# A change to a kernel

A Trainium2 kernel in raw Bass. Each change is traced through the code before it is run; then its result is given, and at the end why.

## The inputs

From the reference program:

~~~python
kernel_name = 'mk_prb_d1_jaxref_r8_cf0fcd'
_drawn_inputs = setup_inputs
def setup_inputs(seed: int=0):
    np.random.seed(seed)
    _w = jnp.asarray
    def _L0_attn_setup():
        import jax, jax.numpy as jnp
        import numpy as np
        N_HEAD = 16
        NEG_INF = jnp.finfo(jnp.float32).min
        key = jax.random.key(seed)
        k1, k2, k3, k4 = jax.random.split(key, 4)
        B, T, C = (4, 256, 128)
        x = jax.random.normal(k1, (B, T, C), dtype=jnp.float32)
        w_attn = jax.random.normal(k2, (C, 3 * C), dtype=jnp.float32) * C ** (-0.5)
        w_proj = jax.random.normal(k3, (C, C), dtype=jnp.float32) * C ** (-0.5)
        decay_raw = jax.random.normal(k4, (N_HEAD,), dtype=jnp.float32)
        return {'x': x, 'w_attn': w_attn, 'w_proj': w_proj, 'decay_raw': decay_raw}
    _L0_attn_in = _L0_attn_setup()
    def _L0_ffn_setup():
        import jax, jax.numpy as jnp
        import numpy as np
        B, T, D = (2, 256, 128)
        E, DFF, TOPK = (8, 512, 2)
        TEMPERATURE = 1.0
        key = jax.random.key(seed)
        k_x, k_w1, k_w2, k_r = jax.random.split(key, 4)
        x = jax.random.normal(k_x, (B, T, D), dtype=jnp.float32)
        W1 = jax.random.normal(k_w1, (E, DFF, D), dtype=jnp.float32) * 0.02
        W2 = jax.random.normal(k_w2, (E, D, DFF), dtype=jnp.float32) * 0.02
        Wr = jax.random.normal(k_r, (E, D), dtype=jnp.float32) * 0.02
        return {'x': x, 'W1': W1, 'W2': W2, 'Wr': Wr}
    _L0_ffn_in = _L0_ffn_setup()
    _d = {'L0_attn_x': _L0_attn_in['x'], 'L0_attn_w_attn': _L0_attn_in['w_attn'], 'L0_attn_w_proj': _L0_attn_in['w_proj'], 'L0_attn_decay_raw': _L0_attn_in['decay_raw'], 'L0_ffn_W1': _L0_ffn_in['W1'], 'L0_ffn_W2': _L0_ffn_in['W2'], 'L0_ffn_Wr': _L0_ffn_in['Wr']}
    _x0 = _d['L0_attn_x']
    _d['L0_attn_x'] = jax.random.normal(jax.random.fold_in(jax.random.key(seed), 1), (8, 512, 128), dtype=_x0.dtype)
    del _x0
    return _d
def setup_inputs(seed=0):
    import zlib
    import numpy as np
    out = dict(_drawn_inputs(seed))
    spreads = {}
    factors = {}
    for name, (base, spread) in spreads.items():
        noise = np.random.default_rng([zlib.crc32(name.encode()), seed]).standard_normal(out[name].shape)
        drawn = base * np.exp(spread * noise) if base else spread * noise
        out[name] = jnp.asarray(drawn.astype(out[name].dtype))
    for name, factor in factors.items():
        out[name] = (out[name] * factor).astype(out[name].dtype)
    return out
~~~

## The kernel

This version passes the check below. Parts that the changes do not touch are left out, as marked.

~~~python
from contextlib import ExitStack
import concourse.bass as bass
from concourse import mybir
F32 = mybir.dt.float32
F32R = mybir.dt.float32r
I32 = mybir.dt.int32
U32 = mybir.dt.uint32
BF16 = mybir.dt.bfloat16
ALU = mybir.AluOpType
ACT = mybir.ActivationFunctionType
AX = mybir.AxisListType
P = 128
BATCH, SEQ, C = 8, 512, 128
HEADS = 16
HD = C // HEADS
QUADS = 4
QROWS = P // QUADS
GROUPS = HEADS // QUADS
NGROUP = BATCH * GROUPS
TILES = SEQ // P
NTILE = BATCH * TILES
EXPERTS, DFF = 8, 512
FT = DFF // P
EPS = 1e-5
SCALE = float(HD) ** -0.5
NEG = -3.0e38
KINDS = 6
HEAD_ROWS = KINDS * HD
STRIP = 2 * QROWS
UNITS = 10
P1_TILES = (((0, 3),), ((0, 2), (384, 0)), ((0, 1), (256, 1)), ((0, 3),), ((0, 2), (384, 0)))
DVE_BATCHES, POOL_BATCHES = (4, 5, 6, 7), (0, 1, 2, 3)
ROUTE = {2: {0: ("R1",), 1: ("R2",), 3: ("R3",)},
         3: {0: ("R4",), 1: ("R5",), 3: ("R6",)},
         4: {0: ("R7", "GX"), 1: ("CT",), 3: ("R8",)},
         5: {0: ("R9",), 3: ("R10",)},
         6: {0: ("R11",), 3: ("R12",)},
         7: {0: ("R13",), 3: ("R14",)},
         8: {0: ("R15",)},
         11: {0: ("R16",)},
         12: {0: ("R17",)}}
FIRST_SEND_SLOT = 8
ALL_UNITS = UNITS * NGROUP
TOPK = 2
EARLY = {0: {1: (("XB", 24), ("VL", 16), ("LN", 7)),
             2: (("XB", 28), ("VL", 20), ("LN", 8), ("LN", 9), ("CZ", 1)),
             3: (("VL", 24), ("LN", 10), ("LN", 11)),
             4: (("VL", 28), ("RT", 1)) + tuple(("LN", h) for h in range(12, 16)) + (("TL", 0), ("XN", 4), ("RO", 1)) + tuple(
                 (kind, b * GROUPS) for kind, b in (("VS", 4), ("VS", 5), ("VS", 6), ("VS", 7), ("XS", 2), ("XS", 3), ("XS", 4),
                                                    ("XS", 5), ("XS", 6), ("XS", 7)))},
         1: {2: tuple(("LC", b * GROUPS) for b in range(1, BATCH)) + (("CZ", 2),), 4: (("CZ", 3),)}}
FIRST_ROWS_SLOT, ROW_TILES = 1, 4
SENDS = (3, 3, 3, 4, 3, 3, 3, 4, 3, 3)
SECOND_PICK_SLOT = FIRST_SEND_SLOT + len(SENDS)
SLOTS = (BATCH * SEQ * TOPK + EXPERTS * (P - 1)) // P
RING = 8
ROWS_LAG = 2
ROW = C + 2
TOKEN_ROW = 1 + ROW
NOWHERE = 1 << 20
WIDE = C + EXPERTS
NORM_PARTS = (slice(0, TILES), slice(TILES, 4 * TILES), slice(4 * TILES, 6 * TILES), slice(6 * TILES, NTILE))
VCOL = HD + 1
PAIR = 2
VSTEP = PAIR * VCOL
VROW = HEADS * VSTEP + QROWS - VCOL
ACT_UNITS = (0, 1, 6, 7)
GROUPS_BY_POOL = 1
FILLS = 7
PICKS_STEP, GAP_STEP = 12, 13
TWO23 = 8388608.0
LAST_SLOT = NGROUP + 4
EXPERT_SLOT = NGROUP - 2
SUMS = {EXPERT_SLOT: ((0, 0, TOPK), (4, 0, 1)), EXPERT_SLOT + 1: ((1, 0, TOPK),),
        EXPERT_SLOT + 2: tuple((b, 0, TOPK) for b in (2, 3, 5, 6, 7))}
def score_place(tile, quad):
    pair, strip = quad // 2, quad % 2
    i = {3: 3 * pair, 2: 3 * pair + 1, 0: 3 * pair + 1, 1: 2}[tile]
    return 2 * i + strip, {3: 0, 2: 0, 0: 384, 1: pair * 256}[tile]
def act_units(c):
    return ACT_UNITS if c >= GROUPS_BY_POOL else ()
def pool_units(c):
    return tuple(u for u in range(UNITS) if u not in act_units(c))
def units_done(units, c, ready):
    return sum(len(units(k)) for k in range(c)) + sum(u < ready for u in units(c))
def probs_place(tile, quad):
    pair, strip = quad // 2, quad % 2
    if tile == 2:
        return 5 * pair + 4, strip * 256
    return 5 * pair + strip + (0 if tile == 0 else 2), 384 if tile == 3 else 0
def slot_steps(n):
    steps = []
    def step(kind, index, limit, *more):
        if 0 <= index < limit:
            steps.append((kind, index - n, *more))
    def per_batch(kind, phase):
        if (n - phase) % GROUPS == 0:
            b = (n - phase) // GROUPS
            if 0 <= b < BATCH and b >= {"XT": 2, "V": 1, "RB": 2, "XN": 2}.get(kind, 0 if kind in ("YT", "PJ") else 1):
                steps.append((kind, b * GROUPS - n))
    def route(i):
        for kind in ROUTE.get(n, {}).get(i, ()):
            steps.append((kind, 0))
    def p1(i):
        step("P1", n, NGROUP, i)
        route(i)
        steps.extend((kind, c - n, *more) for kind, c, *more in EARLY.get(n, {}).get(i, ()))
    if n > 0:
        step("KD", n + 1, NGROUP)
# ... lines 110 to 125 left out
    if n != 1:
        per_batch("KA", -3)
    per_batch("QA", -2)
    per_batch("VR", -2)
    per_batch("V", -1)
# ... lines 131 to 133 left out
    if n == 1:
        p1(0)
        p1(1)
        per_batch("KA", -3)
    step("PV", n - 2, NGROUP, 0)
    if n != NGROUP:
# ... lines 140 to 160 left out
    p1(4)
    per_batch("XN", -4)
    step("TE", n - 1, NGROUP, 6, 8)
    per_batch("KW", -3)
# ... lines 165 to 172 left out
    if TILES <= first < NTILE:
        steps.append(("NR", 0, first, min(NTILE, first + ROW_TILES)))
    if n == SECOND_PICK_SLOT:
        steps.append(("SR", 0))
    pick, k = divmod(n - FIRST_SEND_SLOT, len(SENDS))
    if 0 <= pick < TOPK:
        steps.append(("SC", 0, pick, sum(SENDS[:k]), sum(SENDS[:k + 1])))
    steps.extend(("PA", 0, *part) for part in SUMS.get(n, ()))
    if (n - 2) % PAIR == PAIR - 1:
        step("OT", n - 2, NGROUP)
    return steps
PROLOGUE = [
    ("BN", 0, 0, 0, 4), ("RS", 0), ("WU", 5), ("WC", 0), ("WU", 8), ("NX", 0), ("LN", 0), ("LN", 1), ("XB", 0), ("LN", 2),
    ("KA", 0), ("QA", 0), ("BN", 0, 1, 4, 16), ("RS", 1), ("XB", 4),
    ("KR", 0), ("QR", 0), ("KM", 0), ("QM", 0), ("KL", 0), ("QL", 0), ("LN", 3), ("CZ", 0),
    ("KW", 0, 0), ("QW", 0, 0), ("KD", 0), ("QD", 0),
    ("XB", 8), ("VL", 0), ("BN", 0, 2, 16, 20), ("XB", 12), ("VL", 4), ("RT", 0), ("BN", 0, 2, 20, 24), ("RS", 2), ("LN", 4),
    ("XB", 16), ("VL", 8), ("BN", 0, 3, 24, 32), ("RS", 3), ("LN", 5), ("XB", 20), ("VL", 12), ("LN", 6),
    ("RO", 0), ("KW", 0, 1), ("QW", 0, 1), ("RB", 4), ("KD", 1), ("QD", 1), ("VS", 4), ("VS", 8), ("VS", 12)]
MISC_KINDS = ("KA", "QA", "PJ", "CT")
def misc_uses():
    uses = {}
    for kind, d, *_ in PROLOGUE:
        if kind in MISC_KINDS:
            uses[kind, d] = len(uses)
    for n in range(LAST_SLOT):
        for kind, d, *_ in slot_steps(n):
            if kind in MISC_KINDS:
                uses[kind, n + d] = len(uses)
    return uses
MISC = misc_uses()
class At:
    def __init__(self, c):
        self.c = c
    def groups(self, per, more=0):
        return per * self.c + more
    def pairs(self, more=0):
        return self.c // PAIR + more
    def batches(self, per, more=0):
        return per * (self.c // GROUPS) + more
    def misc(self, kind, more=0):
        return MISC[kind, self.c] + more
    def misc_before(self, kind, groups, more=0):
        return MISC[kind, self.c - groups] + more
    @property
    def g(self):
        return self.c % GROUPS
    def ring(self, size):
        return self.c % size
    @property
    def parity(self):
        return self.c // GROUPS % 2
def run_prologue(steps):
    for kind, d, *more in PROLOGUE:
        if kind in steps:
            steps[kind](At(d), *more)
def run_slots(steps):
    for n in range(LAST_SLOT):
        for kind, d, *more in slot_steps(n):
            if kind in steps:
                steps[kind](At(n + d), *more)
def build(nc, x_in, w_attn, w_proj, decay_raw, w1t, w2t, out):
    with ExitStack() as ctx:
        def sb(name, shape, dt=F32):
            return ctx.enter_context(nc.sbuf_tensor(name, shape, dt))
        def sem(name):
            return ctx.enter_context(nc.semaphore(name))
        xt_dram = nc.dram_tensor("xt_dram", (BATCH - 2, P, SEQ), F32).ap()
        rstd_dram = nc.dram_tensor("rstd_dram", (NTILE, P), F32).ap()
        v_dram = nc.dram_tensor("v_dram", (BATCH - 1, P, TILES * WIDE), F32).ap()
        rows_dram = nc.dram_tensor("rows_dram", (SLOTS * P, ROW), F32).ap()
        k_dram, q_dram = (nc.dram_tensor(name, (2, HEADS * HEAD_ROWS, SEQ), BF16).ap() for name in ("k_dram", "q_dram"))
        picked_dram = nc.dram_tensor("picked_dram", (BATCH * SEQ * TOPK, C), F32).ap()
        ps1 = ctx.enter_context(nc.psum_tensor("ps1", [P, 4, 512], F32))
        psT = ctx.enter_context(nc.psum_tensor("psT", [P, 2, 512], F32))
        psO = ctx.enter_context(nc.psum_tensor("psO", [P, 512], F32))
        psM = ctx.enter_context(nc.psum_tensor("psM", [P, 512], F32))
        ident = sb("ident", [P, P])
        minus_half = sb("minus_half", [P, NTILE])
        w_qkv = sb("w_qkv", [P, 3 * C + EXPERTS])
        w_q = sb("w_q", [P, C])
        wo = sb("wo", [P, C])
# ... lines 255 to 292 left out
        ones, before = (sb(name, [P, P], BF16) for name in ("ones", "before"))
# ... lines 294 to 334 left out
        vo_free = sem("vo_free")
# ... lines 336 to 341 left out
        w_loaded = sem("w_loaded")
        less_act = sem("less_act")
        pool_consts = sem("pool_consts")
        w_q_ready = sem("w_q_ready")
# ... lines 346 to 355 left out
        centred_copied = sem("centred_copied")
# ... lines 357 to 363 left out
        misc_full = sem("misc_full")
# ... lines 365 to 408 left out
        def xt_start(b):
            return xt[:, b, :] if b < 2 else xt_early[:, b - 2, :]
        def v_stage(b):
            first = 2 * TILES * TOKEN_ROW + (b - 1) * TILES * WIDE
            flat = (xn_all[:].rearrange("p t k -> p (t k)")[:, first:first + TILES * WIDE] if b < 6 else
                    o_q[:] if b == 6 else y_q[:])
            return flat.rearrange("p (t k) -> p t k", k=WIDE)
        def wait_staged(eng, b):
            eng.wait_ge(vo_free, b + 1)
            eng.wait_ge(vm_free, b + 1)
        def vl_banks(b):
            if b > 3:
                return psO, psM
            return (ps1[:, 0], ps1[:, 1]) if b % 2 == 0 else (psO, ps1[:, 3])
        def rstd_stage(n):
            return v_back[:].rearrange("p t k -> p (t k)")[0:NTILE // 2, n * P:(n + 1) * P]
        def wait_v_stored(eng, last):
            eng.wait_ge(v_stored[0], 16 * 5)
            if last:
                eng.wait_ge(v_stored[1], 16)
                eng.wait_ge(v_stored[2], 16)
        def first_half(half, first, end):
            return vl_banks(0)[half][:, 0:2 * WIDE].rearrange("p (t k) -> p t k", k=WIDE)[:, :, first:end]
        def first_logits(half):
            return logits[:].rearrange("p (t e) -> p t e", e=EXPERTS)[:, 2 * half:2 * half + 2, :]
        def xt_bank(b):
            return psM[:] if b == 0 else psT[:, b % 2]
        def parts_bank(kind, at):
            return ps1[:, 2] if kind == "QA" and at.c == 0 else psM[:]
        half, w2_rows = EXPERTS * DFF // 2, w2t.rearrange("e (f p) c -> p (e f) c", p=P)
        w2_parts = (
# ... lines 440 to 442 left out
            def step(at, b, first, end):
                if b not in batches:
                    return
                x, n = x_all[:, b * TILES:(b + 1) * TILES, :], batches.index(b)
                eng.wait_ge(picked_loaded[b], 16)
                if b < BATCH // 2:
                    eng.wait_ge(misc_free, MISC["PJ", b * GROUPS] + 1)
                by_pick = picked[b].rearrange("p (t k c) -> p t k c", k=TOPK, c=C)
                for k in range(first, end):
                    engine.tensor_tensor(x, x, by_pick[:, :, k, :], ALU.add).then_inc(summed, 1)
                    eng.wait_ge(summed, TOPK * n + k + 1)
            return step
        def wait_all_sent(eng):
            for j in range(RING):
                eng.wait_ge(y_sent[j], 16 * (SLOTS // RING + (j < SLOTS % RING)))
        def part_rows(dst, at, some):
            return dst[at.parity].rearrange("(r k) s -> r k s", k=KINDS)[some]
        def head_rows(at, first):
            if at.c > 0:
                return slice(0, P)
            return slice(0, QROWS) if first == 0 else slice(QROWS, P)
        with nc.Block() as block:
            @block.sync
            def _(sp):
                def x_rows(b):
                    return x_in[b].rearrange("(t p) c -> p t c", p=P)
                sp.dma_start(x_all[:, 0:TILES, :], x_rows(0)).then_inc(first_x_loaded, 16)
                sp.dma_start(decay_in[:], decay_raw.rearrange("(a h) -> a h", a=1).broadcast_to([P, HEADS])
                             ).then_inc(decay_loaded, 16)
                sp.dma_start(w_qkv[:], w_attn).then_inc(w_loaded, 16)
                for n, (first, end) in enumerate(((1, 4), (4, BATCH))):
                    sp.dma_start(x_all[:, first * TILES:end * TILES, :],
                                 x_in[first:end].rearrange("b (t p) c -> p (b t) c", p=P)).then_inc(x_loaded[n], 16)
                sp.dma_start(wo[:], w_proj).then_inc(consts_dma, 16)
                def fill_step(at, n):
                    if n == 0:
                        sp.wait_ge(slot_table, 2)
                    first, end = n * SLOTS // FILLS, (n + 1) * SLOTS // FILLS
                    sp.dma_start(rows_dram[first * P:end * P].rearrange("(s p) c -> p s c", p=P),
                                 empty_row.rearrange("p (s c) -> p s c", s=1).broadcast_to([P, end - first, ROW])
                                 ).then_inc(filled, 16)
                def xt_store(at):
                    b = at.c // GROUPS
                    sp.wait_ge(xt_copied, b + 1)
                    sp.dma_start(xt_dram[b - 2], xt_early[:, b - 2, :]).then_inc(xt_stored, 16)
                def values_store(at):
                    b = at.c // GROUPS
                    wait_staged(sp, b)
                    sp.dma_start(v_dram[b - 1], v_stage(b).rearrange("p t k -> p (t k)")
                                 ).then_inc(v_stored[max(0, b - 5)], 16)
                def rstd_store(at):
                    n = at.c
                    sp.wait_ge(rstd_copied, n + 1)
                    sp.dma_start(rstd_dram[n * NTILE // 2:(n + 1) * NTILE // 2], rstd_stage(n)).then_inc(rstd_stored, 16)
                def scales_load(at):
                    b = at.c // GROUPS
                    sp.wait_ge(rstd_stored, 16 if b < 4 else 32)
                    if b == 2:
                        sp.wait_ge(xt_scaled, 1)
# ... lines 502 to 506 left out
                def values_load(at):
                    if at.c == GROUPS:
                        wait_v_stored(sp, True)
                        sp.wait_ge(rstd_stored, 32)
                    else:
                        sp.wait_ge(values_ready, at.batches(1, -1))
                    sp.dma_start(v_back[:].rearrange("p t k -> p (t k)"),
                                 v_dram[bass.ds(at.batches(1, -1), 1)].rearrange("b p s -> p (b s)")
                                 ).then_inc(v_loaded, 16)
                def keys_write(at, part=1):
                    sp.wait_ge(misc_free, at.misc("KA", 1))
                    some = head_rows(at, part)
                    rows = part_rows(k_dram, at, some)
                    for first, n in ((0, 3), (3, 2), (5, 1)):
                        sp.dma_start(rows[:, first:first + n], k_parts[some, 0:n]
                                     ).then_inc(k_written if part else k_first, 16)
                def queries_write(at, part=1):
                    sp.wait_ge(misc_free, at.misc("QA", 1))
                    some = head_rows(at, part)
                    rows = part_rows(q_dram, at, some)
                    for part_no, (first, n) in enumerate(((0, 3), (3, 2), (5, 1))):
                        sp.dma_start(rows[:, first:first + n],
                                     q_parts[some, part_no:part_no + 1].broadcast_to([some.stop - some.start, n, SEQ])
                                     ).then_inc(q_written if part else q_first, 16)
                def rows_load(dst, src, at, loaded):
                    heads = src[at.parity].rearrange("(g a b r) s -> g b r a s", g=GROUPS, a=2, b=2)
                    for strip in range(2):
                        sp.dma_start(dst[strip * STRIP:strip * STRIP + HEAD_ROWS, at.ring(4)], heads[at.g, strip]
                                     ).then_inc(loaded[at.g], 16)
                def keys_load(at):
                    if at.c >= 4:
                        sp.wait_ge(p1_full, at.groups(UNITS, -3 * UNITS))
                    if at.c == 0:
                        sp.wait_ge(k_first, 48)
                    elif at.g == 0 or at.c == 1:
                        sp.wait_ge(k_written, at.batches(48, 48))
                    rows_load(k_rows, k_dram, at, k_loaded)
                def queries_load(at):
                    if at.c == 0:
                        sp.wait_ge(q_first, 48)
                    elif at.g == 0 or at.c == 1:
                        sp.wait_ge(q_written, at.batches(48, 48))
                    rows_load(q_rows, q_dram, at, q_loaded)
                def xt_step(at):
                    sp.wait_ge(xt_stored, 16 * (BATCH - 2))
                    sp.wait_ge(misc_free, at.misc_before("QA", GROUPS, 1))
                    sp.dma_start(xt[:, at.parity, :],
                                 xt_dram[bass.ds(at.batches(1, -2), 1)].rearrange("b p s -> p (b s)")
                                 ).then_inc(xt_loaded, 16)
# ... lines 556 to 558 left out
                def load_w1(s):
                    start = sp.value_load(expert_at[0:1, bass.ds(s, 1)], min_val=0, max_val=(EXPERTS - 1) * DFF)
                    sp.dma_start(slot_w1[s % RING], w1t[:, bass.ds(start, DFF)]).then_inc(w1_loaded[s % RING], 16)
                def load_rows(s):
                    sp.dma_start(slot_rows[s % RING], rows_dram[s * P:(s + 1) * P, :]
                                 ).then_inc(rows_loaded[s % RING], 16)
# ... lines 565 to 580 left out
                def picked_load(at):
                    wait_all_sent(sp)
                    for b in (4, 0, 5, 1, 2, 6, 3, 7):
                        sp.dma_start(picked[b], picked_dram.rearrange("(p b t k) c -> b p (t k c)", b=BATCH, t=TILES, k=TOPK)[b]
                                     ).then_inc(picked_loaded[b], 16)
                def next_loads(at, s):
                    if s + RING < SLOTS:
                        sp.wait_ge(up_full, s + 1)
                        load_w1(s + RING)
                    done = s - ROWS_LAG
                    if done >= 0 and done + RING < SLOTS:
                        sp.wait_ge(y_sent[done % RING], 16 * (done // RING + 1))
                        load_rows(done + RING)
# ... lines 594 to 611 left out
            def _(pool):
# ... lines 613 to 635 left out
                def rstd_step(at):
                    n = at.c
                    tiles = NORM_PARTS[n]
                    pool.wait_ge(var_ready, 3 * n + 3)
                    nc.gpsimd.tensor_tensor(rstd[:, tiles], var_eps[:, tiles], minus_half[:, tiles], ALU.pow
                                            ).then_inc(rstd_ready, 1)
                def rows_step(at, first, end):
                    if first == 2 * TILES:
                        pool.wait_ge(v_stored[0], 16 * 5)
                    for t in range(first, end):
                        nc.gpsimd.tensor_scalar(xn_all[:, t, 3:], x_all[:, t, :], mean[:, t:t + 1], rstd[:, t:t + 1],
                                                ALU.subtract, ALU.mult).then_inc(rows_normal, 1)
                def logits_step(at):
                    b = at.c // GROUPS
                    wait_staged(pool, b)
                    dst = logits[:].rearrange("p (t e) -> p t e", e=EXPERTS)[:, b * TILES:(b + 1) * TILES, :]
                    pool.wait_ge(rstd_ready, 2 if b < 4 else 3 if b < 6 else 4)
                    scale = rstd[:, b * TILES:(b + 1) * TILES].rearrange("p (t a) -> p t a", a=1)
                    nc.gpsimd.tensor_tensor(dst, v_stage(b)[:, :, C:], scale.broadcast_to([P, TILES, EXPERTS]), ALU.mult
                                            ).then_inc(logits_ready, 1)
                def causal_step(at):
                    g = at.c
                    pool.wait_ge(wdist_ready, (g + 1) * QUADS)
                    w = wdist[:, g * QUADS:(g + 1) * QUADS, SEQ - P:]
                    nc.gpsimd.affine_select(out=w, in_=w, compare_op=ALU.is_ge, fill=-NEG, base=0,
                                            pattern=[[0, QUADS], [-1, P]], channel_multiplier=1
                                            ).then_inc(wdist_causal, 1)
# ... lines 663 to 686 left out
                def slot_send(at, s):
                    pool.wait_ge(y_ready, s + 1)
                    nc.gpsimd.nop(nofuse=True)
                    nc.gpsimd.indirect_dma_start(
                        out=picked_dram, out_offset=bass.IndirectOffsetOnAxis(
                            ap=slot_rows[s % RING][:, 0:1].bitcast(U32), axis=0),
                        in_=slot_y[s % RING], in_offset=None, bounds_check=last_row, oob_is_err=False
                    ).then_inc(y_sent[s % RING], 16)
# ... lines 695 to 698 left out
            def _(act):
# ... lines 700 to 705 left out
                def ln_step(at):
                    h = at.c
                    if h == 0:
                        act.wait_ge(act_init, 3)
                        act.wait_ge(decay_ready, 1)
                    nc.scalar.activation(wdist[:, h, :], log_dist, ACT.Ln, bias=1.0, scale=decay[:, h:h + 1]
                                         ).then_inc(wdist_ready, 1)
                def xt_copy(at):
                    b = at.c // GROUPS
                    act.wait_ge(xt_full, b + 1)
                    nc.scalar.activation(xt_start(b), xt_bank(b), ACT.Copy).then_inc(xt_copied, 1)
                def wide_copy(at):
                    b = at.c // GROUPS
                    act.wait_ge(vl_full, b + 1)
                    if b == 0:
                        act.wait_ge(dve_init, 1)
                        nc.scalar.activation(value_cols[:, 0, 0:2, :, 0:HD], first_half(0, 0, C).rearrange(
                            "p t (h d) -> p t h d", d=HD), ACT.Copy)
                        nc.scalar.activation(first_logits(0), first_half(0, C, WIDE), ACT.Copy).then_inc(vo_free, 1)
                        return
                    nc.scalar.activation(v_stage(b)[:, 0:2, :],
                                         vl_banks(b)[0][:, 0:2 * WIDE].rearrange("p (t k) -> p t k", k=WIDE), ACT.Copy
                                         ).then_inc(vo_free, 1)
                def load_exp(at):
                    nc.scalar.activation(dec_exp[:], dec_abs[:], ACT.Exp, scale=-1.0)
                def rstd_copy(at):
                    act.wait_ge(rstd_turned, at.c + 1)
                    nc.scalar.activation(rstd_stage(at.c), psO[0:NTILE // 2, SEQ - P:], ACT.Copy).then_inc(rstd_copied, 1)
                def gap_step(at):
                    act.wait_ge(gates_step, GAP_STEP)
                    nc.scalar.activation(gap_exp, gap_exp, ACT.Exp).then_inc(gap_ready, 1)
                def counts_copy(at):
                    act.wait_ge(misc_full, at.misc("CT", 1))
                    nc.scalar.activation(counts[:].rearrange("p t e -> p (t e)"), psM[:, 0:(NTILE + 1) * EXPERTS], ACT.Copy
                                         ).then_inc(misc_free, 1)
                def less_act_step(at, units):
                    r = at.ring(2)
                    for u in units:
                        act.wait_ge(p1_free, at.groups(UNITS, u + 1))
                        part, pair = scores[:, r, u, :], u // (UNITS // 2)
                        quad = 2 * pair + u % 2
                        nc.scalar.activation(part, part, ACT.Identity, scale=-1.0,
                                             bias=row_max[:, r, TILES - 1, quad:quad + 1]).then_inc(less_act, 1)
                def hi_step(kind, parts, written, first_written):
                    def step(at):
                        act.wait_ge(misc_full, at.misc(kind, 1))
                        if at.c > 0:
                            act.wait_ge(written, at.batches(48))
                        if at.c == GROUPS:
                            act.wait_ge(first_written, 48)
                        nc.scalar.activation(parts[:, 0], parts_bank(kind, at), ACT.Copy).then_inc(hi_ready, 1)
                    return step
                def mid_step(kind, number, parts):
                    def step(at):
                        act.wait_ge(rest_ready, at.batches(2, number))
                        nc.scalar.activation(parts[:, 1], parts_bank(kind, at), ACT.Copy).then_inc(mid_ready, 1)
                    return step
# ... lines 763 to 785 left out
                def hidden_step(at, s):
                    s += 1
                    act.wait_ge(up_full, s + 1)
                    if s >= 2:
                        act.wait_ge(down_full, s - 1)
                    nc.scalar.activation(hidden_t[:, s % 2], ps1[:, s % 2], ACT.Silu).then_inc(hidden_ready, 1)
                parts = {"KA": hi_step("KA", k_parts, k_written, k_first), "KM": mid_step("KA", 1, k_parts),
                         "QA": hi_step("QA", q_parts, q_written, q_first), "QM": mid_step("QA", 2, q_parts),
                         "V": v_step, "TE": exp_step, "TL": load_exp, "RT": rstd_copy,
                         "XB": xt_copy, "VL": wide_copy, "LN": ln_step, "GX": gap_step, "CT": counts_copy,
                         "SA": less_act_step, "MI": lambda at: hidden_step(at, -1), "MU": hidden_step}
                run_prologue(parts)
                run_slots(parts)
            @block.vector
            def _(dve):
# ... lines 801 to 817 left out
                def norm_stats(at, n, first, end):
# ... lines 819 to 822 left out
                    if end < NORM_PARTS[n].stop:
                        return
                    last.then_inc(stats_ready, 1)
                    if n == 0:
                        dve.wait_ge(decay_loaded, 16)
                        v.tensor_scalar(dec_neg[:], decay_in[:], -1.0, None, ALU.mult).then_inc(row_masks_step, 1)
                        dve.wait_ge(row_masks_step, 1)
                        v.tensor_tensor(dec_abs[:], decay_in[:], dec_neg[:], ALU.max).then_inc(dve_init, 1)
                    norm_sums(n)
                    if n == 0:
                        dve.wait_ge(ident_ready, 3)
                        v.tensor_scalar(dist, dist, 0.0, None, ALU.max).then_inc(dve_init, 1)
                        scaled_weights()
                        dve.wait_ge(dve_init, 1)
                        v.memset(value_cols[:, :, :, :, HD:], 1.0).then_inc(w_q_ready, 1)
                        dve.wait_ge(act_init, 2)
                        v.scalar_tensor_tensor(out=decay[:], in0=decay_in[:], scalar=0.0, in1=dec_log[:],
                                               op0=ALU.max, op1=ALU.add).then_inc(decay_ready, 1)
                def scaled_weights():
                    dve.wait_ge(centred_full, 1)
                    v.tensor_scalar(w_q[:], ps1[:, 0, 0:C], SCALE, None, ALU.mult).then_inc(w_q_ready, 1)
                    v.tensor_copy(w_qkv[:, C:], ps1[:, 0, C:3 * C + EXPERTS]).then_inc(centred_copied, 1)
                def normalise(at):
                    dve.wait_ge(rstd_ready, 1)
                    for t in range(TILES):
                        last = v.tensor_scalar(xn_all[:, t, 3:], x_all[:, t, :], mean[:, t:t + 1],
                                               rstd[:, t:t + 1], ALU.subtract, ALU.mult)
                    last.then_inc(xn_ready, 1)
                def rest_step(kind, number, parts):
                    def step(at):
                        dve.wait_ge(hi_ready, at.batches(2, number))
                        bank = parts_bank(kind, at)
                        nc.vector.tensor_tensor(bank, bank, parts[:, 0], ALU.subtract).then_inc(rest_ready, 1)
                    return step
                def lo_step(kind, number, parts):
                    def step(at):
                        dve.wait_ge(mid_ready, at.batches(2, number))
                        nc.vector.tensor_tensor(parts[:, 2], parts_bank(kind, at), parts[:, 1], ALU.subtract
                                                ).then_inc(misc_free, 1)
                    return step
# ... lines 863 to 872 left out
                def scale_tokens(at):
                    b = at.c // GROUPS
                    dve.wait_ge(scales_loaded, 16 * b)
                    if b == 1:
                        dve.wait_ge(xt_copied, 2)
                        dve.wait_ge(vl_full, 2)
                    else:
                        dve.wait_ge(xt_loaded, 16 * (b - 1))
                    v.tensor_tensor(xt[:, at.parity, :], xt[:, at.parity, :], yt[:], ALU.mult).then_inc(xt_scaled, 1)
                number_parts = {"VL": wide_copy,
                                "KR": rest_step("KA", 1, k_parts), "KL": lo_step("KA", 1, k_parts),
                                "QR": rest_step("QA", 2, q_parts), "QL": lo_step("QA", 2, q_parts), "XN": scale_tokens}
                number_parts["BN"] = norm_stats
                run_prologue({**number_parts, "BN": norm_stats, "NX": normalise})
                done = [0]
                def step(instruction):
                    done[0] += 1
                    instruction.then_inc(gates_step, 1)
                    dve.wait_ge(gates_step, done[0])
                lg = logits[:].rearrange("p (t e) -> p t e", e=EXPERTS)
                def wide(t):
                    return t.rearrange("p (t a) -> p t a", a=1).broadcast_to([P, NTILE, EXPERTS])
                ranks = rank[:].rearrange("p (a e) -> p a e", a=1).broadcast_to([P, NTILE, EXPERTS])
                def best_of(src, top, pick):
                    step(v.tensor_reduce(top, src, AX.X, ALU.max))
                    step(v.tensor_tensor(pick[:], src, wide(top), ALU.is_equal))
                def best_rank(pick):
                    step(v.tensor_tensor(pick[:], pick[:], ranks, ALU.mult))
                    step(v.tensor_reduce(best, pick[:], AX.X, ALU.max))
                def first_best(pick):
                    step(v.tensor_tensor(pick[:], pick[:], wide(best), ALU.is_equal))
                def route_best1(at):
                    dve.wait_ge(logits_ready, BATCH - 1)
                    dve.wait_ge(vo_free, 1)
                    dve.wait_ge(vm_free, 1)
                    dve.wait_ge(ident_ready, 4)
                    best_of(lg, top1, pick1)
                def route_rank1(at):
                    best_rank(pick1)
                def route_pick1(at):
                    first_best(pick1)
                    step(v.scalar_tensor_tensor(out=masked[:], in0=pick1[:], scalar=NEG, in1=lg,
                                                op0=ALU.mult, op1=ALU.add))
                def route_best2(at):
                    best_of(masked[:], top2, pick2)
                def route_rank2(at):
                    best_rank(pick2)
                def route_pick2(at):
                    first_best(pick2)
                    step(v.tensor_tensor(picks[:], pick1[:], pick2[:], ALU.add))
                    assert done[0] == PICKS_STEP
                def route_gap(at):
                    step(v.tensor_tensor(gap_exp, top2, top1, ALU.subtract))
                    assert done[0] == GAP_STEP
                def route_gates(at):
                    dve.wait_ge(gap_ready, 1)
                    step(v.tensor_scalar(gate1[:], gap_exp, 1.0, None, ALU.add))
                    step(v.reciprocal(gate1[:], gate1[:]))
                    step(v.tensor_tensor(gate2[:], gate1[:], gap_exp, ALU.mult))
                def running_sum(a, b, d):
                    v.tensor_copy(b[:, 0:d], a[:, 0:d])
                    step(v.tensor_tensor(b[:, d:], a[:, d:], a[:, 0:EXPERTS - d], ALU.add))
                def route_slots(at):
                    dve.wait_ge(misc_free, MISC["CT", 4] + 1)
                    step(v.tensor_scalar(n_slots[:], counts[:, NTILE, :], 1.0 / P,
                                         (P - 1.0) / P - (P - 1.0) / (2 * P), ALU.mult, ALU.add))
                    step(v.tensor_scalar(n_slots[:], n_slots[:], TWO23, None, ALU.add))
                    step(v.tensor_scalar(n_slots[:], n_slots[:], TWO23, None, ALU.subtract))
                def route_ends(at):
                    running_sum(n_slots, ends_a, 1)
                    running_sum(ends_a, ends_b, 2)
                    running_sum(ends_b, ends_a, 4)
                def route_starts(at):
                    step(v.tensor_tensor(ends_b[:], ends_a[:], n_slots[:], ALU.subtract))
                    step(v.tensor_scalar(ends_b[:], ends_b[:], float(P), None, ALU.mult))
                def route_places(at):
                    step(v.tensor_tensor(places_f[:], counts[:, 0:NTILE, :],
                                         ends_b[:].rearrange("p (a e) -> p a e", a=1).broadcast_to([P, NTILE, EXPERTS]),
                                         ALU.add))
                def place_of(k, pick):
                    step(v.tensor_tensor(pick[:], pick[:], places_f[:], ALU.mult))
                    step(v.tensor_reduce(place, pick[:], AX.X, ALU.add))
                    step(v.tensor_copy(places[:, k, :], place))
                def route_place1(at):
                    place_of(0, pick1)
                def route_place2(at):
                    place_of(1, pick2)
                def set_rows(k, gate):
                    v.tensor_copy(xn_all[:, :, 0].bitcast(I32), places[:, k, :])
                    v.tensor_copy(xn_all[:, :, 1].bitcast(I32), row_ids[:, k, :])
                    v.tensor_copy(xn_all[:, :, 2], gate[:]).then_inc(rows_ready, 1)
                def route_first(at):
                    dve.wait_ge(slot_table, 5)
                    set_rows(0, gate1)
                def spread(t, axis, n):
                    return t.rearrange("p (a b) -> p a b", **{axis: 1}).broadcast_to([P, SLOTS, EXPERTS])
                def route_past(at):
                    step(v.tensor_tensor(past, spread(slot_no, "b", SLOTS), spread(ends_a[:], "a", EXPERTS), ALU.is_ge))
                    step(v.tensor_reduce(slot_expert, past, AX.X, ALU.add))
                def route_experts(at):
                    step(v.tensor_scalar(slot_expert, slot_expert, EXPERTS - 1.0, float(DFF), ALU.min, ALU.mult))
                    v.tensor_copy(expert_at[:], slot_expert).then_inc(slot_table, 1)
# ... lines 975 to 997 left out
                def send_second(at):
                    dve.wait_ge(rows_sent, 16 * NTILE)
                    set_rows(1, gate2)
# ... lines 1001 to 1030 left out
                def turn_back(at):
                    if at.c == NGROUP - GROUPS:
                        return
                    dve.wait_ge(y_scaled, at.batches(GROUPS // PAIR, GROUPS // PAIR))
                    v.transpose(yt[:], y_q[:, 0:SEQ]).then_inc(y_turned, 1)
# ... lines 1036 to 1048 left out
                def token_copy(s):
                    dve.wait_ge(slot_xt_full, s + 1)
                    v.tensor_copy(slot_xt[:, s % 2], ps1[:, 2 + s % 2, 0:P]).then_inc(slot_xt_ready, 1)
                def first_tokens(at):
                    token_copy(0)
                    token_copy(1)
                def next_tokens(at, s):
                    if s + 2 < SLOTS:
                        token_copy(s + 2)
                def slot_out(at, s):
                    dve.wait_ge(down_full, s + 1)
                    v.tensor_scalar(slot_y[s % RING], psT[:, s % 2, 0:C], slot_rows[s % RING][:, 1:2], None,
                                    ALU.mult).then_inc(y_ready, 1)
                run_slots({**number_parts, "P1": p1_step, "SR": send_second, "OT": turn_outputs, "YT": turn_back, "PJ": pj_step,
                           "R1": route_best1, "R2": route_rank1, "R3": route_pick1, "R4": route_best2,
                           "R5": route_rank2, "R6": route_pick2, "R7": route_gap, "R8": route_gates,
# ... lines 1065 to 1070 left out
            def _(pe):
                pe.wait_ge(ident_ready, 4)
                mm = nc.tensor.matmul
                def misc_use(at, kind):
                    if MISC[kind, at.c]:
                        pe.wait_ge(misc_free, at.misc(kind))
                def warm_up(at):
                    for _ in range(at.c):
                        mm(ps1[:, 3, 0:P], ident[:], ident[:], start=True, stop=True)
                def xt_turn(at):
                    b = at.c // GROUPS
                    if b == 0:
                        pe.wait_ge(xn_ready, 1)
                    else:
                        pe.wait_ge(x_loaded[b // TILES], 16)
                    if b >= 3:
                        pe.wait_ge(xt_copied, b - 1)
                    for t in range(TILES):
                        tile = xn_all[:, t, 3:] if b == 0 else x_all[:, b * TILES + t, :]
                        last = nc.tensor.transpose(xt_bank(b)[:, t * P:(t + 1) * P], tile, ident[:])
                    last.then_inc(xt_full, 1)
                def centre_weights(at):
                    pe.wait_ge(centre_ready, 1)
                    pe.wait_ge(w_loaded, 16)
                    mm(ps1[:, 0, 0:3 * C + EXPERTS], centre, w_qkv[:], start=True, stop=True).then_inc(centred_full, 1)
                def rstd_turn(at):
                    n = at.c
                    pe.wait_ge(rstd_ready, 4 if n else 2)
                    pe.wait_ge(vo_free, BATCH if n else 2)
                    nc.tensor.transpose(psO[0:NTILE // 2, SEQ - P:], rstd[:, n * NTILE // 2:(n + 1) * NTILE // 2], ident[:]
                                        ).then_inc(rstd_turned, 1)
                def wide_step(at):
                    b = at.c // GROUPS
                    pe.wait_ge(xt_copied, b + 1)
                    if b >= 2:
                        pe.wait_ge(vo_free, b - 1 if b < 4 else b)
                        pe.wait_ge(vm_free, b - 1 if b < 5 else b)
                    if b == 0:
                        pe.wait_ge(centred_copied, 1)
                    if b == 3:
                        pe.wait_ge(rstd_copied, 1)
                    if b == 4:
                        pe.wait_ge(misc_free, MISC["KA", 0] + 1)
                    for t in range(TILES):
                        bank = vl_banks(b)[t // 2]
                        last = mm(bank[:, t % 2 * WIDE:(t % 2 + 1) * WIDE], xt_start(b)[:, t * P:(t + 1) * P],
                                  w_qkv[:, 2 * C:], start=True, stop=True)
                    last.then_inc(vl_full, 1)
                def counts_step(at):
                    misc_use(at, "CT")
                    pe.wait_ge(gates_step, PICKS_STEP)
                    mm(psM[:, 0:NTILE * EXPERTS], before[:], picks[:].rearrange("p t e -> p (t e)"), start=True, stop=False)
                    mm(psM[:, NTILE * EXPERTS:(NTILE + 1) * EXPERTS], ones[:], picks[:, NTILE - 1, :], start=False, stop=False)
                    for t in range(NTILE - 1):
                        last = mm(psM[:, (t + 1) * EXPERTS:(NTILE + 1) * EXPERTS], ones[:],
                                  picks[:, t:t + 1, :].broadcast_to([P, NTILE - t, EXPERTS]),
                                  start=False, stop=t == NTILE - 2)
                    last.then_inc(misc_full, 1)
                def all_heads_step(kind, w):
                    def step(at):
                        if at.c > 0:
                            misc_use(at, kind)
                        elif kind == "KA":
                            pe.wait_ge(xt_copied, 1)
                        if kind == "KA" and at.c > 0:
                            pe.wait_ge(xt_scaled, at.batches(1))
                        if kind == "KA" and at.c == GROUPS:
                            pe.wait_ge(vm_free, BATCH)
                        if at.c == 0:
                            pe.wait_ge(w_q_ready, 2)
                        mm(parts_bank(kind, at), w, xt[:, at.parity, :], start=True, stop=True).then_inc(misc_full, 1)
                    return step
                def p1_step(at, i):
                    if i == 0:
                        pe.wait_ge(q_loaded[at.g], at.batches(32, 32))
                        pe.wait_ge(k_loaded[at.g], at.batches(32, 32))
                    step = at.c * UNITS // 2 + i
                    if step == 0:
                        pe.wait_ge(vo_free, 3)
                        pe.wait_ge(vm_free, 3)
                    if step == 1:
                        pe.wait_ge(vm_free, 4)
                        pe.wait_ge(misc_free, MISC["QA", 0] + 1)
                    if step >= 2:
                        pe.wait_ge(p1_free, 2 * step - 2)
                    if at.c == EXPERT_SLOT and i < 2:
                        pe.wait_ge(slot_xt_ready if i else hidden_ready, SLOTS)
                    for k, (col, tile) in enumerate(P1_TILES[i]):
                        pair = k if i == 2 else i // 3
                        n = (tile + 1) * P
                        for strip in range(2):
# ... lines 1162 to 1168 left out
                def turn_step(at, w0, w1):
                    for w in range(w0, w1):
# ... lines 1171 to 1183 left out
                        elif v < 4:
                            blocks = [(t, 1, 2 * pair + v - 2) for t in range(1, 4)] + [(3, 3, 2 * pair + v - 2)]
                        else:
                            blocks = [(t, 2, 2 * pair + strip) for strip in range(2) for t in range(2, 4)]
                        for place, (t, key, quad) in enumerate(blocks):
# ... lines 1189 to 1193 left out
                def pv_step(at, chunk):
                    if chunk == 0 and at.c == 0:
                        pe.wait_ge(vo_free, BATCH)
                        pe.wait_ge(rstd_copied, 2)
                    second = at.g % PAIR == 1
# ... lines 1199 to 1205 left out
                    for quad in range(QUADS):
                        (unit, a), n = probs_place(tile, quad), SEQ - tile * P
                        first = (at.g * QUADS + quad) * VSTEP + (0 if second else VCOL)
                        last = mm(psO[quad * QROWS:(quad + 1) * QROWS, tile * P:],
                                  values[:, at.parity, tile, first:first + QROWS],
# ... lines 1211 to 1233 left out
                def turn_tokens(s):
                    pe.wait_ge(rows_loaded[s % RING], 16 * (s // RING + 1))
                    if s >= 2:
                        pe.wait_ge(slot_xt_ready, s - 1)
                    nc.tensor.transpose(ps1[:, 2 + s % 2, 0:P], slot_rows[s % RING][:, 2:], ident[:]
                                        ).then_inc(slot_xt_full, 1)
# ... lines 1240 to 1248 left out
                def first_slots(at):
                    pe.wait_ge(slot_table, 6)
                    pe.wait_ge(p1_free, EXPERT_SLOT * UNITS)
                    turn_tokens(0)
                    turn_tokens(1)
                    up(0)
                def next_slot(at, s):
                    up(s + 1)
                    if s + 2 < SLOTS:
                        turn_tokens(s + 2)
# ... lines 1259 to 1278 left out
def kernel(L0_attn_x, L0_attn_w_attn, L0_attn_w_proj, L0_attn_decay_raw, L0_ffn_W1, L0_ffn_W2, L0_ffn_Wr):
# ... lines 1280 to 1292 left out
    args = [nc.dram_tensor(k, v.shape, mybir.dt.from_np(v.dtype), kind="ExternalInput").ap() for k, v in arrays.items()]
    out = nc.dram_tensor("out", (BATCH, SEQ, C), F32, kind="ExternalOutput").ap()
# ... lines 1295 to 1297 left out
~~~

## The check

Each version is built for the chip and then run in the instruction-level simulator with its race detector on. The run must end, and the outputs must be finite and agree with the reference within bounds. A version can fail by a data race, a semaphore race, a deadlock, NaN or inf, wrong values, a read of memory that it has not written, or a refusal by the build. The simulator fills memory that was never written with NaN and refuses most reads of bytes that still belong to an earlier tile.

## Change 1, to the kernel above

~~~diff
--- before.py
+++ after.py
@@ -42,13 +42,14 @@
 FIRST_SEND_SLOT = 8
 ALL_UNITS = UNITS * NGROUP
 TOPK = 2
-EARLY = {0: {1: (("XB", 24), ("VL", 16), ("LN", 7)),
-             2: (("XB", 28), ("VL", 20), ("LN", 8), ("LN", 9), ("CZ", 1)),
-             3: (("VL", 24), ("LN", 10), ("LN", 11)),
-             4: (("VL", 28), ("RT", 1)) + tuple(("LN", h) for h in range(12, 16)) + (("TL", 0), ("XN", 4), ("RO", 1)) + tuple(
+EARLY = {0: {1: (("VL", 20), ("LN", 8), ("LN", 9)),
+             2: (("VL", 24), ("LN", 10), ("LN", 11), ("CZ", 1)),
+             3: (("VL", 28),) + tuple(("LN", h) for h in range(12, 16)) + (("TL", 0),),
+             4: (("XN", 4),) + tuple(
                  (kind, b * GROUPS) for kind, b in (("VS", 4), ("VS", 5), ("VS", 6), ("VS", 7), ("XS", 2), ("XS", 3), ("XS", 4),
                                                     ("XS", 5), ("XS", 6), ("XS", 7)))},
-         1: {2: tuple(("LC", b * GROUPS) for b in range(1, BATCH)) + (("CZ", 2),), 4: (("CZ", 3),)}}
+         1: {0: (("BN", 0, 3, 28, 32),), 1: (("RS", 3),), 3: (("CZ", 2),),
+             4: (("RT", 1), ("RO", 1)) + tuple(("LC", b * GROUPS) for b in range(1, BATCH)) + (("CZ", 3),)}}
 FIRST_ROWS_SLOT, ROW_TILES = 1, 4
 SENDS = (3, 3, 3, 4, 3, 3, 3, 4, 3, 3)
 SECOND_PICK_SLOT = FIRST_SEND_SLOT + len(SENDS)
@@ -182,12 +183,13 @@
         step("OT", n - 2, NGROUP)
     return steps
 PROLOGUE = [
-    ("BN", 0, 0, 0, 4), ("RS", 0), ("WU", 5), ("WC", 0), ("WU", 8), ("NX", 0), ("LN", 0), ("LN", 1), ("XB", 0), ("LN", 2),
-    ("KA", 0), ("QA", 0), ("BN", 0, 1, 4, 16), ("RS", 1), ("XB", 4),
+    ("BN", 0, 0, 0, 4), ("RS", 0), ("WU", 5), ("WC", 0), ("WU", 2), ("NX", 0), ("WQ", 0), ("LN", 0), ("LN", 1), ("XB", 0),
+    ("LN", 2), ("KA", 0), ("QA", 0), ("BN", 0, 1, 4, 12), ("XB", 4),
     ("KR", 0), ("QR", 0), ("KM", 0), ("QM", 0), ("KL", 0), ("QL", 0), ("LN", 3), ("CZ", 0),
     ("KW", 0, 0), ("QW", 0, 0), ("KD", 0), ("QD", 0),
-    ("XB", 8), ("VL", 0), ("BN", 0, 2, 16, 20), ("XB", 12), ("VL", 4), ("RT", 0), ("BN", 0, 2, 20, 24), ("RS", 2), ("LN", 4),
-    ("XB", 16), ("VL", 8), ("BN", 0, 3, 24, 32), ("RS", 3), ("LN", 5), ("XB", 20), ("VL", 12), ("LN", 6),
+    ("XB", 8), ("VL", 0), ("BN", 0, 1, 12, 16), ("RS", 1), ("XB", 12), ("VL", 4), ("BN", 0, 2, 16, 20), ("LN", 4),
+    ("XB", 16), ("VL", 8), ("BN", 0, 2, 20, 24), ("RS", 2), ("LN", 5), ("XB", 20), ("VL", 12), ("RT", 0), ("LN", 6),
+    ("BN", 0, 3, 24, 28), ("XB", 24), ("VL", 16), ("LN", 7), ("XB", 28),
     ("RO", 0), ("KW", 0, 1), ("QW", 0, 1), ("RB", 4), ("KD", 1), ("QD", 1), ("VS", 4), ("VS", 8), ("VS", 12)]
 MISC_KINDS = ("KA", "QA", "PJ", "CT")
 def misc_uses():
@@ -467,9 +469,9 @@
                 def x_rows(b):
                     return x_in[b].rearrange("(t p) c -> p t c", p=P)
                 sp.dma_start(x_all[:, 0:TILES, :], x_rows(0)).then_inc(first_x_loaded, 16)
+                sp.dma_start(w_qkv[:], w_attn).then_inc(w_loaded, 16)
                 sp.dma_start(decay_in[:], decay_raw.rearrange("(a h) -> a h", a=1).broadcast_to([P, HEADS])
                              ).then_inc(decay_loaded, 16)
-                sp.dma_start(w_qkv[:], w_attn).then_inc(w_loaded, 16)
                 for n, (first, end) in enumerate(((1, 4), (4, BATCH))):
                     sp.dma_start(x_all[:, first * TILES:end * TILES, :],
                                  x_in[first:end].rearrange("b (t p) c -> p (b t) c", p=P)).then_inc(x_loaded[n], 16)
@@ -832,13 +834,12 @@
                     if n == 0:
                         dve.wait_ge(ident_ready, 3)
                         v.tensor_scalar(dist, dist, 0.0, None, ALU.max).then_inc(dve_init, 1)
-                        scaled_weights()
                         dve.wait_ge(dve_init, 1)
                         v.memset(value_cols[:, :, :, :, HD:], 1.0).then_inc(w_q_ready, 1)
                         dve.wait_ge(act_init, 2)
                         v.scalar_tensor_tensor(out=decay[:], in0=decay_in[:], scalar=0.0, in1=dec_log[:],
                                                op0=ALU.max, op1=ALU.add).then_inc(decay_ready, 1)
-                def scaled_weights():
+                def scaled_weights(at):
                     dve.wait_ge(centred_full, 1)
                     v.tensor_scalar(w_q[:], ps1[:, 0, 0:C], SCALE, None, ALU.mult).then_inc(w_q_ready, 1)
                     v.tensor_copy(w_qkv[:, C:], ps1[:, 0, C:3 * C + EXPERTS]).then_inc(centred_copied, 1)
@@ -883,7 +884,7 @@
                                 "KR": rest_step("KA", 1, k_parts), "KL": lo_step("KA", 1, k_parts),
                                 "QR": rest_step("QA", 2, q_parts), "QL": lo_step("QA", 2, q_parts), "XN": scale_tokens}
                 number_parts["BN"] = norm_stats
-                run_prologue({**number_parts, "BN": norm_stats, "NX": normalise})
+                run_prologue({**number_parts, "BN": norm_stats, "WQ": scaled_weights, "NX": normalise})
                 done = [0]
                 def step(instruction):
                     done[0] += 1
@@ -1096,7 +1097,7 @@
                 def rstd_turn(at):
                     n = at.c
                     pe.wait_ge(rstd_ready, 4 if n else 2)
-                    pe.wait_ge(vo_free, BATCH if n else 2)
+                    pe.wait_ge(vo_free, BATCH if n else 4)
                     nc.tensor.transpose(psO[0:NTILE // 2, SEQ - P:], rstd[:, n * NTILE // 2:(n + 1) * NTILE // 2], ident[:]
                                         ).then_inc(rstd_turned, 1)
                 def wide_step(at):
@@ -1107,9 +1108,8 @@
                         pe.wait_ge(vm_free, b - 1 if b < 5 else b)
                     if b == 0:
                         pe.wait_ge(centred_copied, 1)
-                    if b == 3:
+                    if b == 4:
                         pe.wait_ge(rstd_copied, 1)
-                    if b == 4:
                         pe.wait_ge(misc_free, MISC["KA", 0] + 1)
                     for t in range(TILES):
                         bank = vl_banks(b)[t // 2]
~~~

### Trace

1. Diff inventory, in its order.
 - EARLY: XB 24, XB 28, VL 16, LN 7 leave slot 0. VL 20/24/28 move one place earlier. BN(3,28,32), RS 3, RT 1, RO 1, LC and CZ 2 now sit in slot 1. Touches psO, psM, psT, xt_early, v_stage, rstd, logits, wdist.
 - PROLOGUE: WU 8 becomes WU 2 (ps1 bank 3). New kind WQ after NX. BN parts split. RT 0 moves behind VL 12. XB 24, VL 16 and XB 28 are added.
 - sync: the w_qkv and decay loads swap places (w_loaded, decay_loaded).
 - norm_stats: the `scaled_weights()` call leaves. It sat before the value_cols memset.
 - scaled_weights takes `at` and is reached as "WQ". Touches w_q, w_qkv, ps1 bank 0, w_q_ready, centred_copied.
 - rstd_turn: the n=0 wait goes from vo_free 2 to 4.
 - wide_step: the rstd_copied 1 wait moves from b=3 to b=4.

2. psO around RT 0. VL 12 (b=3) writes psO and ps1 bank 3. RT 0 then waits `vo_free` 4, which is ACT's copy of b=3, and writes psO[0:16, 384:512]. VL 16 (b=4) writes psO again, after `pe.wait_ge(rstd_copied, 1)` and vo_free 4. Could b=3 meet an uncopied transpose? No: RT 0 now follows b=3 on PE. ACT keeps the same order, VL 12 then RT. For rstd, `rstd_ready` 2 covers tiles 0..15, exactly the 16 columns turned.

3. psM for VL 16 in the prologue. XB 0 and KA 0 used psM. `misc_free >= MISC["KA", 0] + 1` is 1, and KL increments it after the last read of psM. QA 0 lives in ps1 bank 2. VL 20 waits vo_free 5 and vm_free 5, VL 24 waits 6, VL 28 waits 7, and each count is reached by the preceding batch's copies. The xt_copied needs of 6, 7 and 8 are met by XB 20, 24 and 28, all in the prologue. These waits order every reuse.

4. psT for XB 24 and XB 28. b=6 waits xt_copied 5 and b=7 waits 6, so the same-parity bank has been copied. The x_loaded index is b // 4 = 1, correct for batches 4..7.

5. Does RT 1 in slot 1 reach the next writer of psO? RT 1 waits rstd_ready 4 and vo_free 8. The first PV is in slot 2 and holds `pe.wait_ge(rstd_copied, 2)`. RS 3 is earlier (slot 1, place 1), behind BN 28..32 at place 0. For a stall: DVE's BN follows P1(1,0), and in slot 1 p1(0) and p1(1) come early. The printed waits all name earlier list entries. The statistics waits in norm_stats and the pool dictionary are left out; no claim rests on them.

6. LC moves to slot 1, place 4. LC for b >= 6 needs rstd_ready 4, given by RS 3 earlier on Pool. R1 in slot 2 waits logits_ready 7. rows_step overwrites the v_stage area only from tile 8 on (8*131 = 1048, the start of v_stage(1)), and NR comes after p1(4) in the list. The order of reads before writes is kept.

7. CZ and LN. CZ 1 in slot 0 needs wdist_ready 8; LN 0..7 are now all in the prologue. CZ 2 needs 12; LN 11 is in slot 0. CZ 3 needs 16; LN 15 is in slot 0. All come earlier.

8. RO 1 and v_back. RT 1's ACT copy writes rstd_stage(1) inside v_back. `values_load` at c == 4 waits rstd_stored 32. RB 4 (b=1) needs only 16, from RO 0, which precedes it. Nothing waits on a later SP entry in the printed code.

9. The DMA swap. The two loads have separate semaphores: PE waits w_loaded 16 and DVE waits decay_loaded 16. The order of issue carries no dependence.

10. scaled_weights. The old DVE order was:
 - tensor_scalar to w_q, w_q_ready 1;
 - `v.tensor_copy(w_qkv[:, C:], ...)`, centred_copied 1;
 - `v.memset(value_cols...)`, w_q_ready 2.
 So reaching w_q_ready 2 meant that the memset, which DVE runs after the w_qkv copy, had finished. The new order is:
 - memset, w_q_ready 1 (inside BN 0);
 - NX, xn_ready 1;
 - WQ: tensor_scalar to w_q, w_q_ready 2;
 - tensor_copy to w_qkv[:, C:], centred_copied 1.
 The value 2 now comes before the w_qkv copy.

11. Who reads w_qkv[:, C:] first? For KA 0, all_heads_step waits `xt_copied` 1 and `w_q_ready` 2, then issues `mm(parts_bank(kind, at), w, xt[:, at.parity, :], ...)`. The line that binds w for KA is left out. w_q holds only the scaled first C columns, and wide_step reads from 2 * C on, so the key weights are w_qkv[:, C:2C]; no other printed SBUF buffer holds centred key weights. The copy spans columns C to 3C+8 and covers them.

12. Is another path ordering KA 0 behind the copy? xt_copied 1 comes from ACT after xt_full 1, and PE's transposes wait `xn_ready` 1. That increment is on NX, which DVE runs before WQ, so it does not cover the copy. PE's own `centred_full` precedes WQ. The `centred_copied` wait stands only in wide_step at b == 0, that is VL 0, after KA 0 and QA 0 on PE. LN's decay_ready is also incremented before WQ. No chain closes it.

13. Could timing alone hide it? XB 0 takes four transposes and an ACT copy, so the DVE copy may well land first and the values may be right. The Trainium skill's overview says engines run in parallel and synchronise only through semaphores. The write and the read of w_qkv[:, C:2C] therefore stay unordered, and a race detector looks for exactly that.

14. Other effects of the move. QA 0 reads w_q, covered by w_q_ready 2. ps1 bank 0 is read by WQ and next written by VL 0, which waits centred_copied 1. WU 2 writes only bank 3. ACT writes value_cols 0:HD while the memset writes HD:, so they are disjoint.

15. Weighing. The bank moves, RT shifts and slot moves close on printed waits. The fault is that KA 0's w_q_ready 2 no longer implies the DVE copy into w_qkv[:, C:]. It is met early in the prologue and exists on every schedule. The one inferred link is KA's weight operand. The forecast is a data race on w_qkv between DVE's copy and the PE's first key matmul.

Verdict before the run: it fails with a data race (chance of passing: 6 in 100).

### Result

The version failed with a data race.

~~~text
RaceCondition: Single-core race (core 0)
READ(w_qkv) without proper synchronization with prior op WRITE(w_qkv) which is DVE instruction #23, but this READ is only synchronized with DVE instructions through #22.
Prior Instruction I-3982 : DVE TensorCopy out=[dt.float32@w_qkv_set+128:[[392, 128], [1, 264]]] in=[dt.float32@ps1_set+128:[[2048, 128], [1, 264]]]  update:S[centred_copied]++1
Current Instruction I-5583 :  PE Matmult wait:S[w_q_ready]>=2 out=[dt.float32@psM_set:[[512, 128], [1, 512]]] in=[dt.float32@xt_set:[[1024, 128], [1, 512]], dt.float32@w_qkv_set+128:[[392, 128], [1, 128]]] start_tensor_calc=True stop_tensor_calc=True tile_size=(128, 128) tile_position=(0, 0)  update:S[misc_full]++1
~~~

## Trying a fix

Steps 10 to 12 found this fault: I-3982 is `scaled_weights`' `v.tensor_copy(w_qkv[:, C:], ...)`, DVE #23; I-5583 is KA 0, whose `w_q_ready` 2 reaches only #22. KA 0 needs its own `centred_copied` wait; QA 0 and VL 0 follow it on PE.

~~~diff
--- before.py
+++ after.py
@@ -1133,4 +1133,5 @@
                         elif kind == "KA":
                             pe.wait_ge(xt_copied, 1)
+                            pe.wait_ge(centred_copied, 1)
                         if kind == "KA" and at.c > 0:
                             pe.wait_ge(xt_scaled, at.batches(1))
~~~

The copy itself increments `centred_copied`, so the new wait orders KA 0 after the write of `w_qkv[:, C:]`. It cannot deadlock: WQ waits only for `centred_full`, which WC gives earlier on PE, and NX before WQ needs RS 0 alone. No count changes. The remaining risk is a second fault behind the first, in the moved BN 3, RS 3 or RT 1, whose waits are partly left out; the printed ones close. Chance of passing: 87 in 100.

The patched version passed the check.

The run confirms that the fault is gone and that no second one showed; the patched version was not run on a chip. The patch cures the fault and keeps the whole change. "KA 0 needs its own `centred_copied` wait" is too narrow: in `scaled_weights`, issuing the `tensor_copy` before the `tensor_scalar` would let `w_q_ready` 2 cover the copy, an order not run. The patch gives up no overlap of KA 0 with the copy that was correct.

## Why change 1 failed

The deciding rule comes from the code and the message: a count on a semaphore covers only the instructions up to the one that gives that count. The Trainium skill's overview agrees that engines synchronise only through semaphores. Before the change the `value_cols` memset gave the second `w_q_ready` after the copy, which protected the key matmul. A chip has the same gap: the matmul could take uncentred or half-rewritten key weights. Whether its timing would hide that is not run.

The trace in hindsight. The forecast of the trace was right. Steps 10 to 12 decided it and hold. Step 11 inferred the KA weight operand, whose binding line is left out, from the printed buffers; the message settles it. Step 5 left the slot 1 statistics waits open; the patched version passes with one wait added, so the check found no fault in them, nor in the bank and slot moves of steps 2 to 8. The trace named no second fault.

To carry over. When a compute instruction that increments a semaphore is moved past another compute instruction's increment of the same semaphore, recount which instruction gives each awaited value, and check that every compute write the waiter relies on comes no later than that instruction on its engine or is ordered by another wait or a drain.
